# A change to a kernel

A Trainium2 kernel in raw Bass. Each change is traced through the code before it is run; then its result is given, and at the end why.

## The inputs

From the reference program:

~~~python
kernel_name = 'mk_hybrid_d2_jaxref_r8_b9fbe5'
~~~

The reference program's inputs, by name, type and shape:

~~~text
L0_attn_a_x: float32 [16, 256, 128]
L0_attn_a_ln_w: float32 [128]
L0_attn_a_ln_b: float32 [128]
L0_attn_a_w_qkv: float32 [128, 192]
L0_attn_a_w_out: float32 [64, 128]
L0_attn_b_Wg: float32 [128, 128]
L0_attn_b_Wc: float32 [128, 128]
L0_attn_b_w1: float32 [128, 128]
L0_attn_b_w2: float32 [128, 128]
L0_attn_b_w3: float32 [128, 128]
L0_attn_b_ln_w: float32 [128]
L0_attn_b_ffn_w: float32 [128]
L0_ffn_router_w: float32 [160, 128]
L0_ffn_expert_bias: float32 [160]
L0_ffn_w_gate: float32 [160, 64, 128]
L0_ffn_w_down: float32 [160, 128, 64]
L0_ffn_w_gate_shared: float32 [64, 128]
L0_ffn_w_down_shared: float32 [128, 64]
L1_attn_a_W_in: float32 [128, 512]
L1_attn_a_b_in: float32 [512]
L1_attn_a_conv_w: float32 [256, 1, 4]
L1_attn_a_conv_b: float32 [256]
L1_attn_a_A: float32 [256, 16]
L1_attn_a_C: float32 [256, 16]
L1_attn_a_Dp: float32 [256]
L1_attn_a_W_out: float32 [256, 128]
L1_attn_a_b_out: float32 [128]
L1_attn_b_wq: float32 [128, 128]
L1_attn_b_wk: float32 [128, 128]
L1_attn_b_wv: float32 [128, 128]
L1_attn_b_wo: float32 [128, 128]
L1_ffn_W_r: float32 [128, 128]
L1_ffn_W_k: float32 [128, 128]
L1_ffn_W_v: float32 [128, 128]
L1_ffn_mu_r: float32 [128]
L1_ffn_mu_k: float32 [128]
~~~

## The kernel

This version passes the check below. Parts that the changes do not touch are left out, as marked.

~~~python
from contextlib import ExitStack
import concourse.bass as bass
from concourse import mybir
F32 = mybir.dt.float32
BF16 = mybir.dt.bfloat16
I32 = mybir.dt.int32
ACT = mybir.ActivationFunctionType
ALU = mybir.AluOpType
AX = mybir.AxisListType
P = 128
D = 128
SEQ = 256
# ... lines 13 to 22 left out
HROWS = 64
NEG = -1.0e30
START = 2
class Signal:
    def __init__(self, nc, ctx, name, per=1, steps=STEPS, start=START):
        self.sem = ctx.enter_context(nc.semaphore(name))
        self.per, self.steps, self.start = per, steps, start
    def at(self, run, i, c=None):
        return i * self.per + (self.start + run * self.steps * self.per + (self.per if c is None else c))
# ... lines 32 to 36 left out
def program(nc, a):
    ctx = ExitStack()
    with ctx:
# ... lines 40 to 42 left out
        def signal(name, per=1, steps=STEPS, start=START):
            s = Signal(nc, ctx, name, per, steps, start)
            signals.append(s)
            return s
        def semaphore(name):
            return ctx.enter_context(nc.semaphore(name))
        psum = ctx.enter_context(nc.psum_tensor("psum", [P, 8, 512], F32))
        X = sb("X", [P, TILES, D])
        ident = sb("ident", [P, P])
# ... lines 52 to 66 left out
        def view(shape, dt=F32, at=None):
            n = 1
            for k in shape[1:]:
                n *= k
            words = n if dt in (F32, I32) else (n + 1) // 2
            o = used[0] if at is None else at
            used[0] = o + words
            assert used[0] <= ARENA, used[0]
            v = arena[0:shape[0], o:o + words]
            if dt != F32:
                v = v.bitcast(dt)
            if len(shape) > 2:
                names = [f"d{k}" for k in range(len(shape) - 1)]
                v = v.rearrange("p (" + " ".join(names) + ") -> p " + " ".join(names),
                                **{m: k for m, k in zip(names[1:], shape[2:])})
            return v
# ... lines 83 to 103 left out
        for t, n in ((ident, "ident"), (identb, "identb"), (mask_kq, "mask_kq"), (mask_qk, "mask_qk")):
# ... lines 105 to 116 left out
        def stand(eng):
            eng.sem_inc(stood, 1)
        def inverse_deviations(pool, i, r, second=None):
            pool.wait_ge(f_mv.sem, f_mv.at(r, i))
            stand(pool)
            scale, offset = (1.0, EPS) if second is None else (1.0 + second, EPS * second)
            pool.tensor_scalar(rstd[:], mv[:, :, 1], scale, offset, ALU.mult, ALU.add).then_inc(f_rstd.sem, 1)
            pool.wait_ge(f_rstd.sem, f_rstd.at(r, i, 1))
            stand(pool)
# ... lines 126 to 159 left out
        a_qt = signal("a_qt", 2, start=START + 2)
        a_kt = signal("a_kt", 2, start=START + 2)
        a_sc = signal("a_sc", 4, start=START + 4)
        a_exp = signal("a_exp", 4)
        a_av = signal("a_av", 4, start=START + 4)
# ... lines 165 to 168 left out
        def cos_vector(dve, layer):
# ... lines 170 to 172 left out
            def squares(s):
                dve.wait_ge(a_qkv.sem, a_qkv.at(0, s))
                dve.tensor_tensor(SQ, QKV[:, :, 0:128], QKV[:, :, 0:128], ALU.mult).then_inc(a_sq.sem, 1)
                dve.wait_ge(a_sq.sem, a_sq.at(0, s))
                dve.tensor_reduce(SS, SQ.rearrange("p t (h d) -> p t h d", d=DH), AX.X, ALU.add).then_inc(a_ss.sem, 1)
            def normal(s):
# ... lines 179 to 182 left out
                for k in range(2):
                    dve.tensor_tensor(
                        QN[:, k], QKV[:, :, 64 * k:64 * k + 64].rearrange("p t (h d) -> p t h d", d=DH),
                        RN[:, :, 8 * k:8 * k + 8].unsqueeze(3).broadcast_to([P, TPI, 8, DH]), ALU.mult).then_inc(link.sem, link.one())
# ... lines 187 to 197 left out
            def divide(i):
# ... lines 199 to 202 left out
                dve.tensor_tensor(OT, psum[:, 3, 0:256], REC, ALU.mult).then_inc(a_ot.sem, 1)
            def add(i):
                dve.wait_ge(a_y.sem, a_y.at(0, i))
                xs = X[:, bass.ds(i * TPI, TPI), :].rearrange("p t d -> p (t d)")
                dve.tensor_tensor(xs, psum[:, 0, :], xs, ALU.add).then_inc(a_x.sem, 1)
            def step(i, u, first=False, left=STEPS):
                if left >= 1:
                    normal(i + 1)
                if not first:
# ... lines 212 to 226 left out
            step(0, 0, first=True)
# ... lines 228 to 302 left out
        def cos_gpsimd(pool, layer):
# ... lines 304 to 309 left out
            def values(s, u):
                pool.wait_ge(a_qkv.sem, a_qkv.at(0, s))
                pool.wait_ge(a_av.sem, a_av.before(0, s - 1))
                stand(pool)
# ... lines 314 to 336 left out
        def head_scores(pe, bank, kt, qt, k):
            pe.matmul(psum[:, bank, 0:256], kt[0:k, 0:128], qt[0:k, :], start=True, stop=False, skip_group_check=True)
            pe.matmul(psum[:, bank, 256:384], kt[0:k, 128:256], qt[0:k, 128:256], start=False, stop=False, skip_group_check=True)
        def mask_scores(pe, bank):
            v = psum[:, bank, :].rearrange("p (a q) -> p a q", q=256)[:, :, 0:128]
            return pe.matmul(v, identb[:], mask_kq[:].unsqueeze(1).broadcast_to([P, 2, P]), start=False, stop=True, skip_group_check=True)
        def weigh_values(pe, n, vp, pr, between=None):
            for half in range(2):
                for kt in range(2):
                    if between is not None and half + kt:
                        between()
                    for r in range(4):
                        lo, hi = (0, 256) if kt == 0 else (128, 256)
                        mm = pe.matmul(psum[32 * r:32 * r + 32, 3, 256 * half + lo:256 * half + hi],
# ... lines 351 to 353 left out
                                       skip_group_check=True, tile_position=(0, 32 * r))
            return mm
        def cos_tensor(pe, layer):
            pe.wait_ge(constants, 17)
            def project(s):
# ... lines 359 to 361 left out
                for j in range(TPI):
                    mm = pe.matmul(psum[:, 1 + j // 2, 192 * (j % 2):192 * (j % 2) + 192], XT[:, P * j:P * j + P],
                                   w_qkv[:], start=True, stop=True, skip_group_check=True)
# ... lines 365 to 379 left out
            def scores(i, u, n):
# ... lines 381 to 384 left out
                for r in range(4):
                    b, h = r // 2, n + 4 * (r % 2)
                    c, lo = h // 2, HROWS * (h % 2)
                    head_scores(pe, 4 + r, KT[lo:lo + HROWS, u, b, c], QT[lo:lo + HROWS, u, b, c], SPLIT)
# ... lines 389 to 397 left out
            def output(i):
                pe.wait_ge(a_ot.sem, a_ot.at(0, i))
                for b in range(2):
                    for t in range(2):
                        mm = pe.matmul(psum[:, 0, P * (2 * b + t):P * (2 * b + t) + P], OT[:, P * t:P * t + P],
                                       w_out[:, b, :], start=True, stop=True, skip_group_check=True)
                mm.then_inc(a_y.sem, 1)
            def step(i, u, first=False, left=STEPS):
                scores(i, u, 0)
                scores(i, u, 1)
                if not first:
# ... lines 409 to 432 left out
            step(0, 0, first=True)
# ... lines 434 to 452 left out
        def front_stats(dve, i, r):
            link = Order(f_link, r, i)
            for j in range(TPI):
                dve.bn_stats(stats[:, j, :], X[:, bass.ds(i * TPI + j, 1), :].rearrange("p a d -> p (a d)")).then_inc(link.sem, link.one())
            dve.wait_ge(link.sem, link.so_far())
            stand(dve)
# ... lines 459 to 464 left out
        def front_scale(dve, i, r, saved=None, saved_run=0):
# ... lines 466 to 469 left out
            for j in range(TPI):
                dve.tensor_scalar(XN[:, j, :], X[:, bass.ds(i * TPI + j, 1), :].rearrange("p a d -> p (a d)"),
                                  mv[:, j, 0:1], rstd[:, j:j + 1], ALU.subtract, ALU.mult).then_inc(f_xn.sem, 1)
# ... lines 473 to 475 left out
        def front_tensor(pe, i, r):
            pe.wait_ge(f_xn.sem, f_xn.at(r, i))
            pe.wait_ge(f_xt.sem, f_xt.before(r, i))
            for j in range(TPI):
                mm = pe.transpose(psum[:, 0, P * j:P * j + P], XN[:, j, :], ident[:])
# ... lines 481 to 509 left out
        def glru_vector(dve, layer):
# ... lines 511 to 517 left out
            def step(i, left=STEPS):
# ... lines 519 to 523 left out
                dve.tensor_tensor(BETA, psum[:, 2, :], BETA, ALU.mult).then_inc(link.sem, link.one())
                dve.wait_ge(link.sem, link.so_far())
                dve.wait_ge(g_y.sem, g_y.before(0, i))
                stand(dve)
                for b in range(2):
                    s = slice(SEQ * b, SEQ * b + SEQ)
                    dve.tensor_tensor_scan(HX[:, s], KEEP[:, s], BETA[:, s], 0.0, ALU.mult, ALU.add).then_inc(g_hx.sem, 1)
# ... lines 531 to 534 left out
                dve.scalar_tensor_tensor(HN, HX, ffn_w[:, 0:1], RMS, ALU.mult, ALU.mult).then_inc(g_hn.sem, 1)
                sums(1)
                dve.wait_ge(g_sig.sem, g_sig.at(0, i))
                dve.tensor_tensor(GATE, psum[:, 4, :], GATE, ALU.mult).then_inc(link.sem, link.one())
                dve.wait_ge(link.sem, link.so_far())
                dve.tensor_tensor(GATE, psum[:, 5, :], GATE, ALU.mult).then_inc(g_gate.sem, 1)
# ... lines 541 to 544 left out
                xs = X[:, bass.ds(i * TPI, TPI), :].rearrange("p t d -> p (t d)")
# ... lines 546 to 554 left out
        def glru_scalar(act, layer):
            r = front_run(layer)
            with act.Fori(0, STEPS) as i:
# ... lines 558 to 563 left out
                act.activation(BETA, psum[:, 1, :], ACT.Sigmoid).then_inc(g_beta.sem, 1)
                act.activation(KEEP, psum[:, 1, :], ACT.Sigmoid, scale=-1.0).then_inc(g_beta.sem, 1)
# ... lines 566 to 572 left out
                act.activation(GATE, psum[:, 4, :], ACT.Sigmoid).then_inc(g_sig.sem, 1)
# ... lines 574 to 576 left out
        def glru_tensor(pe, layer):
            r = front_run(layer)
            with pe.Fori(0, STEPS) as i:
# ... lines 580 to 590 left out
                for j in range(TPI):
                    s = slice(P * j, P * j + P)
                    pe.matmul(psum[:, 6, s], HX[:, s], ident[:], start=True, stop=False, skip_group_check=True)
                    mm = pe.matmul(psum[:, 6, s], GATE[:, s], w2_t[:], start=False, stop=True, skip_group_check=True)
# ... lines 595 to 613 left out
        def ffn_vector(dve, layer):
            r, run = front_run(layer), earlier(layer)
            dve.memset(XS[:, :, 0:1], 0.0).then_inc(h_zero, 1)
            dve.tensor_scalar(one_minus_mu[:], mu[:], -1.0, 1.0, ALU.mult, ALU.add).then_inc(h_zero, 1)
            def step(i, left=STEPS):
                last = left == 0
                link = Order(h_link, run, i)
                for m in range(2):
                    dve.wait_ge(h_prev.sem, h_prev.at(run, i, m + 1))
                    dve.scalar_tensor_tensor(MIX[:, m], XS[:, :, 1:SEQ + 1], mu[:, m:m + 1], MIX[:, m],
                                             ALU.mult, ALU.add).then_inc(h_mix.sem, 1)
# ... lines 625 to 631 left out
                dve.tensor_tensor(KK, KK, KK, ALU.mult).then_inc(h_k.sem, 1)
                dve.wait_ge(h_v.sem, h_v.at(run, i))
                dve.wait_ge(h_r.sem, h_r.at(run, i))
                dve.tensor_tensor(R_, psum[:, 3, :], R_, ALU.mult).then_inc(h_mul.sem, 1)
                dve.wait_ge(h_mul.sem, h_mul.at(run, i))
                xs = X[:, bass.ds(i * TPI, TPI), :].rearrange("p t d -> p (t d)")
# ... lines 638 to 647 left out
        def ffn_scalar(act, layer):
# ... lines 649 to 658 left out
            def step(i, last):
# ... lines 660 to 662 left out
                act.activation(R_, psum[:, 1, :], ACT.Sigmoid).then_inc(h_r.sem, 1)
# ... lines 664 to 733 left out
        def mamba_vector(dve, layer):
# ... lines 735 to 749 left out
            def convolve(i):
# ... lines 751 to 753 left out
                for k in range(TAPS):
                    if k:
                        dve.wait_ge(m_conv.sem, m_conv.at(0, i, 2 * k))
                    for e in range(E2):
                        if k == 0:
                            ins = dve.tensor_scalar(XCS[:, e], XP[:, e, :, 0:SEQ], conv_w[:, e, 0:1], conv_b[:, e:e + 1], ALU.mult, ALU.add)
                        else:
                            ins = dve.scalar_tensor_tensor(XCS[:, e], XP[:, e, :, k:k + SEQ], conv_w[:, e, k:k + 1], XCS[:, e], ALU.mult, ALU.add)
# ... lines 762 to 768 left out
            with dve.Fori(0, STEPS) as i:
# ... lines 770 to 772 left out
                for e in range(E2):
                    dve.scalar_tensor_tensor(ym(e), XC[:, e, bass.ds(i * W, W)], m_d[:, e:e + 1], psum[:, 1 + e, :], ALU.mult, ALU.add).then_inc(m_ym.sem, 1)
                for e in range(E2):
                    dve.wait_ge(m_ym.sem, m_ym.at(0, i, e + 1))
                    dve.tensor_tensor(ym(e), ym(e), Z[:, e, bass.ds(i * W, W)], ALU.mult).then_inc(m_ym.sem, 1)
                xt = X[:, bass.ds(i * TPI, TPI), :]
# ... lines 779 to 781 left out
                xs = X[:, bass.ds(i * TPI, TPI), :].rearrange("p t d -> p (t d)")
                dve.tensor_tensor(xs, psum[:, 3, :], xs, ALU.add).then_inc(m_x.sem, 1)
        m_xc = signal("m_xc")
        def mamba_scalar(act, layer):
            r = front_run(layer)
            act.wait_ge(m_zero, 1)
            def step(i):
# ... lines 789 to 797 left out
                for e in range(E2):
                    act.activation(Z[:, e, bass.ds(i * W, W)], psum[:, 1 + E2 + e, :], ACT.Sigmoid, bias=b_in[:, E2 + e:E2 + e + 1]).then_inc(m_xp.sem, 1)
                act.wait_ge(m_conv.sem, m_conv.at(0, i))
                act.activation(XC[:, :, bass.ds(i * W, W)], XCS.rearrange("p e b q -> p e (b q)"), ACT.Copy).then_inc(m_xc.sem, 1)
                act.wait_ge(m_u_ps.sem, m_u_ps.at(0, i))
                act.activation(U16[:, bass.ds(i * 2, 2), :], psum[0:STATE, 5, :].rearrange("p (b q) -> p b q", b=2), ACT.Copy).then_inc(m_u.sem, 1)
            def recur(g, first, last):
                for t in range(first, last):
# ... lines 806 to 821 left out
        def mamba_sync(sp, layer):
            def spread(g):
                sp.wait_ge(m_u.sem, m_u.at(0, (g + 1) * STEPS // 2 - 1))
                if g:
                    sp.wait_ge(m_spread, 16 * HALF)
                for s in range(HALF):
                    sp.dma_start(U[STATE * s:STATE * s + STATE, g, :], U16[:, HALF * g + s, :]).then_inc(m_spread, 16)
            def collect(g):
                sp.wait_ge(m_h[g], SEQ)
                for s in range(HALF):
                    sp.dma_start(H16[:, HALF * g + s, :], H[STATE * s:STATE * s + STATE, g, :]).then_inc(m_gather, 16)
# ... lines 833 to 835 left out
            sp.wait_ge(m_gather, 16 * HALF)
            collect(1)
        def mamba_tensor(pe, layer):
# ... lines 839 to 851 left out
            def output(i):
                pe.wait_ge(m_ym.sem, m_ym.before(0, i))
                for e in range(E2):
                    mm = pe.matmul(psum[:, 1 + e, :], m_ct[:, e, :], H16[:, bass.ds(i * 2, 2), :].rearrange("p b q -> p (b q)"), start=True, stop=True)
# ... lines 856 to 858 left out
                for j in range(TPI):
                    s = slice(P * j, P * j + P)
                    for e in range(E2):
                        mm = pe.matmul(psum[:, 3, s], YM[:, e, s], m_wo[:, e, :], start=(e == 0), stop=(e == E2 - 1), skip_group_check=True)
# ... lines 863 to 899 left out
        r_qt = signal("r_qt", 8, start=START + 8)
        r_kt = signal("r_kt", 4, start=START + 4)
# ... lines 902 to 904 left out
        r_sc = signal("r_sc", 8, start=START + 8)
        r_exp = signal("r_exp", 8, start=START + 8)
        r_av = signal("r_av", 8, start=START + 8)
# ... lines 908 to 912 left out
        def rope_vector(dve, layer):
# ... lines 914 to 916 left out
            def turn(s):
                link = Order(r_link, 0, s)
                dve.wait_ge(r_qkv.sem, r_qkv.at(0, s))
                for k in range(2):
# ... lines 921 to 923 left out
                    dve.tensor_tensor(RT[:, k].rearrange("p t h (u d) -> p t (h u) d", u=2), x, c, ALU.mult).then_inc(link.sem, link.one())
                    for h in range(2):
                        sn = sin[:, h].unsqueeze(2).broadcast_to([P, TPI, NH, DH // 2])
                        dve.tensor_tensor(RU[:, k, :, :, 4 * h:4 * h + 4], xh[:, :, :, 1 - h, :], sn, ALU.mult).then_inc(link.sem, link.one())
# ... lines 928 to 954 left out
            def divide(i, b):
# ... lines 956 to 960 left out
                dve.tensor_tensor(OT2[:, b], psum[:, 3, 0:256], REC2, ALU.mult).then_inc(r_ot.sem, 1)
# ... lines 962 to 966 left out
            def add(i):
                dve.wait_ge(r_y.sem, r_y.at(0, i))
                xs = X[:, bass.ds(i * TPI, TPI), :].rearrange("p t d -> p (t d)")
                dve.tensor_tensor(xs, psum[:, 0, :], xs, ALU.add).then_inc(r_x.sem, 1)
            def step(i, u, first=False, left=STEPS):
                if left >= 1:
                    largest(i + 1, range(0, 8))
                if not first:
# ... lines 975 to 996 left out
            step(0, 0, first=True)
# ... lines 998 to 1081 left out
        def rope_gpsimd(pool, layer):
# ... lines 1083 to 1091 left out
            def values(s, u):
                pool.wait_ge(r_qkv.sem, r_qkv.at(0, s))
                pool.wait_ge(r_av.sem, r_av.before(0, s - 1))
                stand(pool)
# ... lines 1096 to 1110 left out
        def rope_tensor(pe, layer):
            r = front_run(layer)
            pe.wait_ge(r_zero, 4)
            def project(s, j):
# ... lines 1115 to 1122 left out
                pe.matmul(psum[:, max(0, j - 1), 0:384], XT[:, P * j:P * j + P], w_qkvt[:], start=True, stop=True, skip_group_check=True).then_inc(r_qkv_ps.sem, 1)
# ... lines 1124 to 1146 left out
            def largest(s, u, heads):
                for m in heads:
# ... lines 1149 to 1154 left out
                    pe.matmul(psum[:, bank, 0:128], q[0:SPLIT, 0:128], kk[0:SPLIT, 0:128], start=True, stop=False, skip_group_check=True)
                    pe.matmul(psum[:, bank, 128:384], q[0:SPLIT, 128:256], kk[0:SPLIT, :], start=False, stop=False, skip_group_check=True)
                    v = psum[:, bank, 0:384].rearrange("p (a q) -> p a q", q=P)[:, 0:3:2, :]
                    pe.matmul(v, identb[:], mask_qk[:].unsqueeze(1).broadcast_to([P, 2, P]), start=False, stop=True, skip_group_check=True).then_inc(r_s1.sem, 1)
# ... lines 1159 to 1179 left out
            def output(i):
                pe.wait_ge(r_ot.sem, r_ot.at(0, i))
                for j in range(TPI):
                    mm = pe.matmul(psum[:, 0, P * j:P * j + P], OT2[:, j // 2, P * (j % 2):P * (j % 2) + P], w_ot[:],
                                   start=True, stop=True, skip_group_check=True)
                mm.then_inc(r_y.sem, 1)
            def step(i, u, first=False, left=STEPS):
# ... lines 1187 to 1193 left out
                for g in range(8):
# ... lines 1195 to 1197 left out
                    if g == 0 and not first:
# ... lines 1199 to 1234 left out
            step(0, 0, first=True)
# ... lines 1236 to 1244 left out
        INTER = 64
        ROUTED_SCALE = 2.5
        SLOT_TILES = -(-(TOK * TOPK // P + NE) // 8) * 8
        GROUP = 4
        GROUPS = SLOT_TILES // GROUP
        UNROLL = 4
        GSTEPS = GROUPS // UNROLL
        assert GROUPS % UNROLL == 0 and GROUPS <= P
        EW = INTER + D
        router_t = weight("router_t", [D, NE])
        e_bias = weight("e_bias", [P, NE])
        sh_gate = weight("sh_gate", [D, INTER])
        sh_down = weight("sh_down", [INTER, D])
        earlier_tokens = weight("earlier_tokens", [P, P], BF16)
        other_tokens = weight("other_tokens", [P, P], BF16)
        slot_tile = weight("slot_tile", [P, GROUP])
# ... lines 1261 to 1272 left out
        EXPERT_COL = sb("EXPERT_COL", [P, GROUP])
        EXPERT = sb("EXPERT", [1, GROUP, P], I32)
        used[0] = 0
        MASK = view([P, TILES, NE], BF16)
        COMB = view([P, TILES, NE])
        step_part = used[0]
        PROB = view([P, TPI, NE])
        REST = view([P, TPI, NE])
        SG = view([P, TPI * INTER])
        HE = view([P, TPI * INTER])
        HT = view([INTER, W])
        used[0] = step_part
        XNS = view([P, TPI, D])
        SLOTM = view([P, TPI, NE])
        JUNK = view([P, TOPK, NE], BF16)
        used[0] = step_part
        COUNT = view([P, NE], I32)
        NTILES = view([P, NE])
        INCL = view([P, NE])
        FIRST = view([P, NE])
        JUNK2 = view([P, GROUP, NE], BF16)
        used[0] = max(used[0], step_part + 2 * TPI * NE + 2 * TPI * INTER + W)
# ... lines 1295 to 1303 stand in the diff
        GATHERED = view([P, TPI, TOPK, D])
        cleared = semaphore("cleared")
        e_saved = signal("e_saved", 16)
        e_lg = signal("e_lg")
        e_logit = signal("e_logit", 2)
        e_prob = signal("e_prob")
        e_link = signal("e_link", 2 * TPI + 5)
        e_comb = signal("e_comb")
        e_mask = signal("e_mask")
        e_x = signal("e_x")
        e_h = signal("e_h")
        e_sg = signal("e_sg")
        e_he = signal("e_he")
        e_tr = signal("e_tr")
        e_ht = signal("e_ht")
        e_y = signal("e_y")
        e_cnt = signal("e_cnt")
        o_link = signal("o_link", 9, 1)
        o_row = signal("o_row", 1, 1)
        o_expert = signal("o_expert", 1, 1)
        s_xn = [signal(f"s_xn{j}", 16) for j in range(TPI)]
        s_a = signal("s_a", TPI)
        s_slotm = signal("s_slotm", TPI)
        s_s8 = signal("s_s8", TPI)
        s_idx = signal("s_idx", TPI)
        s_w = signal("s_w", TPI * TOPK)
# ... lines 1330 to 1344 stand in the diff
        g_w = signal("g_w", TPI)
        g_sum = signal("g_sum", TPI * TOPK, start=START + TPI * TOPK)
        def moe_vector(dve, layer):
            r, run = front_run(layer), earlier(layer)
            def route(i, last):
                if not last:
                    front_stats(dve, i + 1, r)
                dve.wait_ge(e_lg.sem, e_lg.at(run, i))
                dve.wait_ge(e_comb.sem, e_comb.before(run, i))
                for k in range(2):
                    dve.tensor_tensor(PROB[:, 2 * k:2 * k + 2, :], psum[:, 6 + k, 0:2 * NE].rearrange("p (t c) -> p t c", t=2),
                                      e_bias[:].unsqueeze(1).broadcast_to([P, 2, NE]), ALU.add).then_inc(e_logit.sem, 1)
                if not last:
                    front_scale(dve, i + 1, r, e_saved, run)
                dve.wait_ge(e_sg.sem, e_sg.at(run, i))
                dve.wait_ge(e_tr.sem, e_tr.before(run, i))
                dve.tensor_tensor(HE, psum[:, 1, 0:TPI * INTER], SG, ALU.mult).then_inc(e_he.sem, 1)
                link = Order(e_link, run, i)
                dve.wait_ge(e_prob.sem, e_prob.at(run, i))
                stand(dve)
                for j in range(TPI):
                    dve.max(M8[:, j], PROB[:, j]).then_inc(link.sem, link.one())
                dve.wait_ge(link.sem, link.so_far())
                stand(dve)
# ... lines 1369 to 1373 left out
                dve.tensor_scalar(MASK[:, bass.ds(i * TPI, TPI), :], REST, 0.0, None, ALU.is_lt).then_inc(e_mask.sem, 1)
# ... lines 1375 to 1377 left out
                dve.scalar_tensor_tensor(REST, REST, 0.0, PROB, ALU.is_lt, ALU.mult).then_inc(link.sem, link.one())
                dve.wait_ge(link.sem, link.so_far())
                dve.tensor_scalar(SUM[:], SUM[:], ROUTED_SCALE, None, ALU.mult).then_inc(link.sem, link.one())
                dve.wait_ge(link.sem, link.so_far())
                dve.tensor_tensor(COMB[:, bass.ds(i * TPI, TPI), :], REST, SUM[:].unsqueeze(2).broadcast_to([P, TPI, NE]), ALU.mult).then_inc(e_comb.sem, 1)
                dve.wait_ge(e_y.sem, e_y.at(run, i))
                xs = X[:, bass.ds(i * TPI, TPI), :].rearrange("p t d -> p (t d)")
# ... lines 1385 to 1402 left out
            dve.tensor_tensor_scan(INCL, ones_row[:], NTILES, 0.0, ALU.mult, ALU.add).then_inc(link.sem, link.one())
            dve.wait_ge(link.sem, link.so_far())
            dve.tensor_tensor(FIRST, INCL, NTILES, ALU.subtract).then_inc(link.sem, link.one())
            for q in range(GROUP):
                ins = dve.scalar_tensor_tensor(JUNK2[:, q], INCL, slot_tile[:, q:q + 1], ones_row[:], ALU.is_le, ALU.mult, accum_out=EXPERT_COL[:, q:q + 1])
# ... lines 1408 to 1410 left out
            dve.tensor_scalar(FIRST, FIRST, float(P), None, ALU.mult).then_inc(link.sem, link.one())
            dve.tensor_scalar(EXPERT_COL[:], EXPERT_COL[:], NE - 1.0, None, ALU.min).then_inc(link.sem, link.one())
            dve.wait_ge(o_row.sem, o_row.at(run, 0))
            dve.tensor_copy(EXPERT[:], psum[0:1, 4, :].rearrange("p (q g) -> p q g", q=GROUP)).then_inc(o_expert.sem, 1)
            link.close()
            def place(i, first):
                for j in range(TPI):
                    t = bass.ds(i * TPI + j, 1)
                    dve.wait_ge(s_a.sem, s_a.at(run, i, j + 1))
                    dve.scalar_tensor_tensor(SLOTM[:, j], psum[:, 2, 0:NE], 1.0, MASK[:, t, :].rearrange("p a e -> p (a e)"),
                                             ALU.add, ALU.mult).then_inc(s_slotm.sem, 1)
                    dve.wait_ge(s_slotm.sem, s_slotm.at(run, i, j + 1))
                    stand(dve)
                    dve.max(S8[:, j], SLOTM[:, j]).then_inc(s_s8.sem, 1)
                    dve.wait_ge(s_s8.sem, s_s8.at(run, i, j + 1))
                    if not first:
                        dve.wait_ge(s_rows[j].sem, s_rows[j].before(2 * run, i))
                    dve.tensor_scalar(SLOTS_NOW[:, j], S8[:, j], -1.0, None, ALU.add).then_inc(s_idx.sem, 1)
                    dve.tensor_scalar(SLOTS[:, t, :].rearrange("p a k -> p (a k)"), S8[:, j], -1.0, None, ALU.add)
                    dve.wait_ge(s_w.sem, s_w.at(run, i, TOPK * j))
                    for k in range(TOPK):
                        dve.scalar_tensor_tensor(JUNK[:, k], SLOTM[:, j], S8[:, j, k:k + 1], COMB[:, t, :].rearrange("p a e -> p (a e)"),
                                                 ALU.is_equal, ALU.mult, accum_out=W8[:, j, k:k + 1]).then_inc(s_w.sem, 1)
                    dve.wait_ge(s_w.sem, s_w.at(run, i, TOPK * j + TOPK))
                    dve.tensor_copy(WEIGHTS[:, t, :].rearrange("p a k -> p (a k)"), W8[:, j]).then_inc(s_wk.sem, 1)
            place(0, True)
            with dve.Fori(1, STEPS) as i:
# ... lines 1438 to 1461 stand in the diff
            dve.wait_ge(s_wk.sem, s_wk.end(run))
            for j in range(TPI):
                dve.tensor_copy(SLOTS_NOW[:, j], SLOTS[:, j]).then_inc(g_idx.sem, 1)
        def sum_rows(dve, i, run, last, tiles):
            for j in tiles:
                x = X[:, bass.ds(i * TPI + j, 1), :].rearrange("p a d -> p (a d)")
                if j == 0:
                    for t in range(TPI):
                        dve.tensor_copy(W8[:, t], WEIGHTS[:, bass.ds(i * TPI + t, 1), :].rearrange("p a k -> p (a k)")).then_inc(g_w.sem, 1)
                    dve.wait_ge(g_w.sem, g_w.at(run, i))
                dve.wait_ge(s_rows[j].sem, s_rows[j].at(2 * run + 1, i))
                if not last:
                    dve.tensor_copy(SLOTS_NOW[:, j], SLOTS[:, bass.ds((i + 1) * TPI + j, 1), :].rearrange("p a k -> p (a k)")).then_inc(g_idx.sem, 1)
                for k in range(TOPK):
                    if k:
                        dve.wait_ge(g_sum.sem, g_sum.at(run, i, TOPK * j + k))
                    dve.scalar_tensor_tensor(x, GATHERED[:, j, k], W8[:, j, k:k + 1], x, ALU.mult, ALU.add).then_inc(g_sum.sem, 1)
        def summed(dve, i, run):
            dve.wait_ge(g_sum.sem, g_sum.at(run, i))
            stand(dve)
        def gather(pool, run):
            with pool.Fori(0, STEPS) as i:
                for j in range(TPI):
                    pool.wait_ge(g_idx.sem, g_idx.at(run, i, j + 1))
                    pool.wait_ge(g_sum.sem, g_sum.at(run, i, TOPK * (j + 1 - TPI)))
                    stand(pool)
                    for k in range(TOPK):
                        pool.indirect_dma_start(out=GATHERED[:, j, k], out_offset=None, in_=slot_results,
                                                in_offset=bass.IndirectOffsetOnAxis(ap=SLOTS_NOW[:, j, k:k + 1], axis=0)).then_inc(s_rows[j].sem, 16)
        def moe_scalar(act, layer):
            r, run = front_run(layer), earlier(layer)
            def tokens(i):
                act.wait_ge(f_xt_ps.sem, f_xt_ps.at(r, i))
                act.wait_ge(e_h.sem, e_h.before(run, i))
                act.activation(XT[:], psum[:, 0, :], ACT.Copy).then_inc(f_xt.sem, 1)
            def route(i, last):
                act.wait_ge(e_h.sem, e_h.at(run, i))
                act.wait_ge(e_he.sem, e_he.before(run, i))
                act.activation(SG, psum[:, 1, 0:TPI * INTER], ACT.Sigmoid).then_inc(e_sg.sem, 1)
                act.wait_ge(e_logit.sem, e_logit.at(run, i))
                act.activation(PROB, PROB, ACT.Sigmoid).then_inc(e_prob.sem, 1)
                if not last:
                    tokens(i + 1)
                act.wait_ge(e_tr.sem, e_tr.at(run, i))
                act.wait_ge(e_y.sem, e_y.before(run, i))
                act.activation(HT, psum[0:INTER, 3, :], ACT.Copy).then_inc(e_ht.sem, 1)
            tokens(0)
            with act.Fori(0, STEPS - 1) as i:
                route(i, False)
            route(STEPS - 1, True)
            def transposed(g, p):
                act.wait_ge(c_tr.sem, c_tr.at(run, g, p + 1))
                act.wait_ge(c_h.sem, c_h.at(run, g, p - 1))
                act.activation(XSBT[:, p], psum[:, p % 2, :], ACT.Copy).then_inc(c_xt.sem, 1)
# ... lines 1516 to 1536 stand in the diff
                    store(g, p)
            for p in range(UNROLL):
                group(0, p, first=(p == 0))
            with act.Fori(1, GSTEPS - 1) as g:
                for p in range(UNROLL):
                    group(g, p)
            for p in range(UNROLL):
                group(GSTEPS - 1, p, left=UNROLL - 1 - p)
            store(GSTEPS - 1, UNROLL)
        def moe_gpsimd(pool, layer):
            r, run = front_run(layer), earlier(layer)
            with pool.Fori(0, STEPS) as i:
                inverse_deviations(pool, i, r)
            pool.wait_ge(cleared, 16)
            with pool.Fori(0, STEPS) as i:
                for j in range(TPI):
                    pool.wait_ge(s_idx.sem, s_idx.at(run, i, j + 1))
                    pool.wait_ge(s_xn[j].sem, s_xn[j].at(run, i))
                    stand(pool)
                    for k in range(TOPK):
                        pool.indirect_dma_start(out=slot_rows, out_offset=bass.IndirectOffsetOnAxis(ap=SLOTS_NOW[:, j, k:k + 1], axis=0),
                                                in_=XNS[:, j], in_offset=None).then_inc(s_rows[j].sem, 16)
            for j in range(TPI):
                pool.wait_ge(s_rows[j].sem, s_rows[j].end(2 * run))
            def load(g, p):
                pool.dma_start(XSB[:, p], rows_of_group(slot_rows, g * UNROLL + p)).then_inc(c_ld[p].sem, 16)
            for p in range(UNROLL):
                load(0, p)
            pool.wait_ge(o_expert.sem, o_expert.at(run, 0))
            for p in range(3):
                expert_weights(pool, 0, p, (3,))
            with pool.Fori(0, GSTEPS - 1) as g:
                for p in range(UNROLL):
                    pool.wait_ge(c_tr.sem, c_tr.at(run, g, p + 1))
                    stand(pool)
                    load(g + 1, p)
                    weights_ahead(pool, run, g, p, 3)
            for p in range(UNROLL - 3):
                weights_ahead(pool, run, GSTEPS - 1, p, 3)
            for p in range(UNROLL):
                pool.wait_ge(c_st[p].sem, c_st[p].end(run))
        def rows_of_group(dram, g):
            return dram[bass.ds(g * (GROUP * P), GROUP * P), :].rearrange("(q s) d -> s q d", q=GROUP)
# ... lines 1580 to 1586 stand in the diff
            expert_weights(eng, g + (p + 3) // UNROLL, (p + 3) % UNROLL, (q,))
        def moe_sync(sp, layer):
            r, run = front_run(layer), earlier(layer)
            with sp.Fori(0, STEPS) as i:
                sp.wait_ge(f_xn.sem, f_xn.at(r, i))
                sp.dma_start(normalised[bass.ds(i * W, W), :].rearrange("(t p) d -> p t d", p=P), XN[:]).then_inc(e_saved.sem, 16)
            sp.wait_ge(e_saved.sem, e_saved.end(run))
            sp.wait_ge(o_row.sem, o_row.at(run, 0))
            for j in range(TPI):
                sp.dma_start(XNS[:, j], normalised[P * j:P * j + P, :]).then_inc(s_xn[j].sem, 16)
            with sp.Fori(1, STEPS) as i:
                for j in range(TPI):
                    sp.wait_ge(s_rows[j].sem, s_rows[j].before(2 * run, i))
# ... lines 1600 to 1611 stand in the diff
            pe.matmul(psum[:, 2, 0:NE], ones[0:1, :], zeros[0:1, 0:NE], start=True, stop=True, skip_group_check=True)
            def count(i):
                pe.wait_ge(e_mask.sem, e_mask.at(run, i))
                for j in range(TPI):
                    mm = pe.matmul(psum[:, 2, 0:NE], onesb[:], MASK[:, bass.ds(i * TPI + j, 1), :].rearrange("p a e -> p (a e)"),
                                   start=False, stop=True, skip_group_check=True)
                mm.then_inc(e_cnt.sem, 1)
            def route(i, first, last):
                pe.wait_ge(f_xt.sem, f_xt.at(r, i))
                pe.wait_ge(e_logit.sem, e_logit.before(run, i))
                for j in range(TPI):
                    o = psum[:, 6 + j // 2, NE * (j % 2):NE * (j % 2) + NE]
                    mm = pe.matmul(o, XT[:, P * j:P * j + P], router_t[:], start=True, stop=True, skip_group_check=True)
                mm.then_inc(e_lg.sem, 1)
                pe.wait_ge(e_he.sem, e_he.before(run, i))
                for j in range(TPI):
                    mm = pe.matmul(psum[:, 1, INTER * j:INTER * j + INTER], XT[:, P * j:P * j + P], sh_gate[:], start=True, stop=True, skip_group_check=True)
                mm.then_inc(e_h.sem, 1)
                if not first:
                    count(i - 1)
                if not last:
                    front_tensor(pe, i + 1, r)
                pe.wait_ge(e_he.sem, e_he.at(run, i))
                pe.wait_ge(e_ht.sem, e_ht.before(run, i))
                stand(pe)
                for j in range(TPI):
                    mm = pe.transpose(psum[0:INTER, 3, P * j:P * j + P], HE[:, INTER * j:INTER * j + INTER], ident[:])
# ... lines 1639 to 1641 left out
                for j in range(TPI):
                    mm = pe.matmul(psum[:, 5, P * j:P * j + P], HT[:, P * j:P * j + P], sh_down[:], start=True, stop=True, skip_group_check=True)
                mm.then_inc(e_y.sem, 1)
            front_tensor(pe, 0, r)
            route(0, True, False)
            with pe.Fori(1, STEPS - 1) as i:
                route(i, False, False)
            route(STEPS - 1, False, True)
            count(STEPS - 1)
            pe.wait_ge(o_link.sem, o_link.at(run, 0))
            pe.matmul(psum[:, 2, 0:NE], ident[:], FIRST, start=True, stop=True, skip_group_check=True)
            pe.wait_ge(constants, 14)
            for q in range(GROUP):
                mm = pe.matmul(psum[0:1, 4, P * q:P * q + P], EXPERT_COL[:, q:q + 1], ident[:], start=True, stop=True, skip_group_check=True)
            mm.then_inc(o_row.sem, 1)
            with pe.Fori(0, STEPS) as i:
                for j in range(TPI):
                    m = MASK[:, bass.ds(i * TPI + j, 1), :].rearrange("p a e -> p (a e)")
                    pe.matmul(psum[:, 2, 0:NE], earlier_tokens[:], m, start=False, stop=True, skip_group_check=True).then_inc(s_a.sem, 1)
                    pe.wait_ge(s_slotm.sem, s_slotm.at(run, i, j + 1))
                    pe.matmul(psum[:, 2, 0:NE], other_tokens[:], m, start=False, stop=True, skip_group_check=True)
            def transposes(g, p):
                pe.wait_ge(c_ld[p].sem, c_ld[p].at(run, g))
                pe.wait_ge(c_xt.sem, c_xt.at(run, g, p - 1))
                for q in range(GROUP):
# ... lines 1667 to 1693 stand in the diff
            hidden(0, 0)
# ... lines 1695 to 1707 stand in the diff
        ENGINES = 4
        def begin(eng):
            eng.wait_ge(primed, 1)
            eng.wait_ge(loaded, 16 * (FIRST_WEIGHTS + 1))
        def barriers(layers):
            return sum(k != "moe" for k in LAYERS[:layers])
        def finish(eng, layer):
            eng.drain().then_inc(phase_done, 1)
            if layer == 0:
                eng.wait_ge(loaded_all, 16 * (len(weights) - FIRST_WEIGHTS))
            eng.wait_ge(phase_done, ENGINES * barriers(layer + 1))
        block = ctx.enter_context(nc.Block())
        @block.sync
        def _(sp):
            for s in signals:
                if s.start:
                    sp.sem_inc(s.sem, s.start)
            sp.sem_inc(primed, 1)
            for t, src in weights[:FIRST_WEIGHTS]:
                sp.dma_start(t[:], src).then_inc(loaded, 16)
            for t, src in weights[FIRST_WEIGHTS:]:
                sp.dma_start(t[:], src).then_inc(loaded_all, 16)
            sp.wait_ge(constants, 14)
            sp.dma_start(slot_rows.rearrange("(p r) d -> p (r d)", p=P).rearrange("p (n z) -> p n z", z=512),
                         zeros[:].unsqueeze(1).broadcast_to([P, SLOT_TILES * D // 512, 512])).then_inc(cleared, 16)
            moe_sync(sp, 1)
            moe_sync(sp, 3)
            mamba_sync(sp, 4)
            sp.wait_ge(phase_done, ENGINES * barriers(len(LAYERS)))
            sp.dma_start(a["out"].rearrange("(t p) d -> p t d", p=P), X[:]).then_inc(stored, 16)
            sp.wait_ge(stored, 16)
# ... lines 1739 to 1820 left out
def layout(inputs):
    import numpy as np
    contiguous = np.ascontiguousarray
    def of(layer):
        return lambda name: np.asarray(inputs[layer + "_" + name])
    out = {}
    w = of("L0_attn_a")
    out["x"] = w("x").reshape(TOK, D)
    out["w_qkv"] = w("w_qkv")
    out["ln_w"], out["ln_b"] = w("ln_w").reshape(D, 1), w("ln_b").reshape(D, 1)
    inner = w("w_out").shape[0]
    w_out = np.zeros((P, 2, D), np.float32)
    w_out[:inner, 0] = w_out[inner:, 1] = w("w_out")
    out["w_out"] = w_out
    w = of("L0_attn_b")
    for name, source in (("wg_t", "Wg"), ("wc_t", "Wc"), ("w1_t", "w1"), ("w2_t", "w2"), ("w3_t", "w3")):
        out[name] = contiguous(w(source).T)
    out["rms_w"], out["ffn_w"] = w("ln_w").reshape(D, 1), w("ffn_w").reshape(D, 1)
    w = of("L0_ffn")
    experts, width = w("w_gate").shape[:2]
    out["router_t"] = contiguous(w("router_w").T)
    out["e_bias"] = contiguous(np.broadcast_to(w("expert_bias").reshape(1, experts), (P, experts)))
# ... lines 1843 to 1849 stand in the diff
    out["other_tokens"] = (~earlier).astype(mybir.dt.np(BF16))
    out["slot_tile"] = np.arange(P * 4, dtype=np.float32).reshape(P, 4)
    w = of("L1_attn_a")
    out["w_in"] = w("W_in").reshape(D, 4, P)
    out["b_in"] = contiguous(w("b_in").reshape(4, P).T)
    out["conv_w"] = contiguous(w("conv_w").reshape(2, P, -1).transpose(1, 0, 2))
    out["conv_b"] = contiguous(w("conv_b").reshape(2, P).T)
    out["m_a"] = contiguous(w("A").reshape(2, P, -1).transpose(1, 0, 2))
    out["m_ct"] = contiguous(w("C").T.reshape(-1, 2, P))
    out["m_d"] = contiguous(w("Dp").reshape(2, P).T)
    out["m_wo"] = contiguous(w("W_out").reshape(2, P, D).transpose(1, 0, 2))
    out["m_bo"] = contiguous(np.broadcast_to(w("b_out").reshape(1, D), (P, D)))
    w = of("L1_ffn")
    for name, source in (("wr_t", "W_r"), ("wk_t", "W_k"), ("wv_t", "W_v")):
        out[name] = contiguous(w(source).T)
    out["mu"] = np.stack([w("mu_r"), w("mu_k")], 1)
    w = of("L1_attn_b")
    order = np.concatenate([np.arange(0, DH, 2), np.arange(1, DH, 2)])
    rows = (np.arange(D // DH)[:, None] * DH + order[None]).reshape(-1)
    out["w_qkvt"] = contiguous(np.concatenate([w("wq")[rows], w("wk")[rows], w("wv")], 0).T)
    out["w_ot"] = contiguous(w("wo").T)
    powers = np.arange(0, DH, 2, dtype=np.float32) / np.float32(DH)
    angles = np.outer(np.arange(SEQ, dtype=np.float32), 1.0 / np.float32(10000.0) ** powers).astype(np.float32)
# ... lines 1873 to 1875 left out
    out["ident"] = np.eye(P, dtype=np.float32)
# ... lines 1877 to 1881 left out
def kernel(**inputs):
# ... lines 1883 to 1893 left out
    return np.asarray(r.results[0]["out"]).reshape(NSEQ, SEQ, D)
~~~

## The check

Each version is built for the chip and then run in the instruction-level simulator with its race detector on. The run must end, and the outputs must be finite and agree with the reference within bounds. A version can fail by a data race, a semaphore race, a deadlock, NaN or inf, wrong values, a read of memory that it has not written, or a refusal by the build. The simulator fills memory that was never written with NaN and refuses most reads of bytes that still belong to an earlier tile.

## Change 1, to the kernel above

~~~diff
--- before.py
+++ after.py
@@ -1295,9 +1295,8 @@
         XSB = view([P, UNROLL, GROUP, D])
         EWB = view([P, UNROLL, GROUP, EW])
         XSBT = view([P, UNROLL, GROUP * P])
-        SGB = view([P, 2, GROUP * INTER])
-        HEB = view([P, 2, GROUP * INTER])
-        HTB = view([INTER, 2, GROUP * P])
+        SGB = view([P, 2, GROUP // 2 * P])
+        HEB = view([P, 2, GROUP // 2 * P])
         YSB = view([P, UNROLL, GROUP, D])
         assert used[0] <= GATHER_AT
         used[0] = GATHER_AT
@@ -1330,15 +1329,13 @@
         s_wk = signal("s_wk", TPI)
         s_rows = [signal(f"s_rows{j}", 16 * TOPK, start=0) for j in range(TPI)]
         c_ld = [signal(f"c_ld{p}", 16, GSTEPS, start=0) for p in range(UNROLL)]
-        c_ew = [[signal(f"c_ew{h}{p}", (32, 16, 16)[h], GSTEPS, start=(START, START, 0)[h]) for p in range(UNROLL)] for h in range(3)]
+        c_ew = [[signal(f"c_ew{h}{p}", (48, 16)[h], GSTEPS, start=(START, 0)[h]) for p in range(UNROLL)] for h in range(2)]
         c_st = [signal(f"c_st{p}", 16, GSTEPS) for p in range(UNROLL)]
         c_tr = signal("c_tr", UNROLL, GSTEPS)
         c_xt = signal("c_xt", UNROLL, GSTEPS)
         c_h = signal("c_h", UNROLL, GSTEPS)
         c_sg = signal("c_sg", UNROLL, GSTEPS)
         c_he = signal("c_he", UNROLL, GSTEPS)
-        c_htr = signal("c_htr", UNROLL, GSTEPS)
-        c_ht = signal("c_ht", UNROLL, GSTEPS)
         c_y = signal("c_y", UNROLL, GSTEPS)
         c_ysb = signal("c_ysb", UNROLL, GSTEPS)
         g_idx = signal("g_idx", TPI)
@@ -1438,24 +1435,20 @@
                 place(i, False)
             def silu(g, p):
                 dve.wait_ge(c_sg.sem, c_sg.at(run, g, p + 1))
-                dve.wait_ge(c_htr.sem, c_htr.at(run, g, p - 1))
-                dve.tensor_tensor(HEB[:, p % 2], psum[:, 2, 256 * (p % 2):256 * (p % 2) + 256], SGB[:, p % 2], ALU.mult).then_inc(c_he.sem, 1)
-            def evacuate(g, p):
-                dve.wait_ge(c_htr.sem, c_htr.at(run, g, p + 1))
                 dve.wait_ge(c_y.sem, c_y.at(run, g, p - 1))
-                dve.tensor_copy(HTB[:, p % 2], psum[0:INTER, 3 + p % 2, :]).then_inc(c_ht.sem, 1)
+                dve.tensor_tensor(HEB[:, p % 2], psum[:, 2 + 5 * (p % 2), 0:256], SGB[:, p % 2], ALU.mult).then_inc(c_he.sem, 1)
             def results(g, p):
                 dve.wait_ge(c_y.sem, c_y.at(run, g, p + 1))
                 dve.wait_ge(c_st[p].sem, c_st[p].before(run, g))
-                dve.tensor_copy(YSB[:, p], psum[:, 5 + p % 2, :].rearrange("p (q d) -> p q d", q=GROUP)).then_inc(c_ysb.sem, 1)
+                first = 3 + 2 * (p % 2)
+                dve.tensor_copy(YSB[:, p].rearrange("p (c h) d -> p h c d", h=2),
+                                psum[:, first:first + 2, 0:256].rearrange("p h (c d) -> p h c d", c=2)).then_inc(c_ysb.sem, 1)
             silu(0, 0)
             with dve.Fori(0, GSTEPS - 1) as g:
                 for p in range(UNROLL):
-                    evacuate(g, p)
                     silu(g + (p + 1) // UNROLL, (p + 1) % UNROLL)
                     results(g, p)
             for p in range(UNROLL):
-                evacuate(GSTEPS - 1, p)
                 if p < UNROLL - 1:
                     silu(GSTEPS - 1, p + 1)
                 results(GSTEPS - 1, p)
@@ -1516,21 +1509,16 @@
             def sigmoid(g, p):
                 act.wait_ge(c_h.sem, c_h.at(run, g, p + 1))
                 act.wait_ge(c_he.sem, c_he.at(run, g, p - 1))
-                act.activation(SGB[:, p % 2], psum[:, 2, 256 * (p % 2):256 * (p % 2) + 256], ACT.Sigmoid).then_inc(c_sg.sem, 1)
+                act.activation(SGB[:, p % 2], psum[:, 2 + 5 * (p % 2), 0:256], ACT.Sigmoid).then_inc(c_sg.sem, 1)
             def store(g, p):
                 act.wait_ge(c_ysb.sem, c_ysb.at(run, g, p))
                 act.dma_start(rows_of_group(slot_results, g * UNROLL + p - 1), YSB[:, (p - 1) % UNROLL]).then_inc(c_st[(p - 1) % UNROLL].sem, 16)
-            act.wait_ge(o_expert.sem, o_expert.at(run, 0))
-            for p in range(3):
-                expert_weights(act, 0, p, (2,))
             transposed(0, 0)
             transposed(0, 1)
             sigmoid(0, 0)
             def group(g, p, first=False, left=UNROLL):
                 if left >= 2:
                     transposed(g + (p + 2) // UNROLL, (p + 2) % UNROLL)
-                if left >= 3:
-                    weights_ahead(act, run, g, p, 2)
                 if left >= 1:
                     sigmoid(g + (p + 1) // UNROLL, (p + 1) % UNROLL)
                 if not first:
@@ -1580,7 +1568,7 @@
         def expert_weights(eng, g, p, tiles):
             for q in tiles:
                 e = eng.value_load(EXPERT[0:1, q, bass.ds(g * UNROLL + p, 1)], min_val=0, max_val=NE - 1)
-                eng.dma_start(EWB[:, p, q], a["expert_w"][bass.ds(e * P, P), :]).then_inc(c_ew[max(q - 1, 0)][p].sem, 16)
+                eng.dma_start(EWB[:, p, q], a["expert_w"][bass.ds(e * P, P), :]).then_inc(c_ew[q // 3][p].sem, 16)
         def weights_ahead(eng, run, g, p, q):
             eng.wait_ge(c_y.sem, c_y.at(run, g, p))
             stand(eng)
@@ -1600,12 +1588,12 @@
                     sp.dma_start(XNS[:, j], normalised[bass.ds(i * W + j * P, P), :]).then_inc(s_xn[j].sem, 16)
             sp.wait_ge(o_expert.sem, o_expert.at(run, 0))
             for p in range(UNROLL):
-                expert_weights(sp, 0, p, (0, 1))
+                expert_weights(sp, 0, p, (0, 1, 2))
             with sp.Fori(0, GSTEPS - 1) as g:
                 for p in range(UNROLL):
                     sp.wait_ge(c_y.sem, c_y.at(run, g, p + 1))
                     stand(sp)
-                    expert_weights(sp, g + 1, p, (0, 1))
+                    expert_weights(sp, g + 1, p, (0, 1, 2))
         def moe_tensor(pe, layer):
             r, run = front_run(layer), earlier(layer)
             pe.wait_ge(constants, 14)
@@ -1667,27 +1655,22 @@
                     mm = pe.transpose(psum[:, p % 2, P * q:P * q + P], XSB[:, p, q], ident[:])
                 mm.then_inc(c_tr.sem, 1)
             def hidden(g, p):
-                for h in range(3):
+                for h in range(2):
                     pe.wait_ge(c_ew[h][p].sem, c_ew[h][p].at(run, g))
                 pe.wait_ge(c_xt.sem, c_xt.at(run, g, p + 1))
                 pe.wait_ge(c_he.sem, c_he.at(run, g, p - 1))
                 for q in range(GROUP):
-                    o = 256 * (p % 2) + INTER * q
-                    mm = pe.matmul(psum[:, 2, o:o + INTER], XSBT[:, p, P * q:P * q + P], EWB[:, p, q, 0:INTER], start=True, stop=True, skip_group_check=True)
+                    o, lo = P * (q // 2), INTER * (q % 2)
+                    mm = pe.matmul(psum[lo:lo + INTER, 2 + 5 * (p % 2), o:o + P], EWB[:, p, q, 0:INTER], XSBT[:, p, P * q:P * q + P],
+                                   start=True, stop=True, skip_group_check=True, tile_position=(0, lo))
                 mm.then_inc(c_h.sem, 1)
-            def hidden_transposes(g, p):
+            def results(g, p):
                 pe.wait_ge(c_he.sem, c_he.at(run, g, p + 1))
-                pe.wait_ge(c_ht.sem, c_ht.at(run, g, p - 1))
-                stand(pe)
-                for q in range(GROUP):
-                    mm = pe.transpose(psum[0:INTER, 3 + p % 2, P * q:P * q + P], HEB[:, p % 2, INTER * q:INTER * q + INTER], ident[:])
-                mm.then_inc(c_htr.sem, 1)
-            def results(g, p):
-                pe.wait_ge(c_ht.sem, c_ht.at(run, g, p + 1))
                 pe.wait_ge(c_ysb.sem, c_ysb.at(run, g, p - 1))
                 for q in range(GROUP):
-                    mm = pe.matmul(psum[:, 5 + p % 2, P * q:P * q + P], HTB[:, p % 2, P * q:P * q + P],
-                                   EWB[0:INTER, p, q, INTER:EW], start=True, stop=True, skip_group_check=True)
+                    c, lo = P * (q // 2), INTER * (q % 2)
+                    mm = pe.matmul(psum[:, 3 + 2 * (p % 2) + q % 2, c:c + P], HEB[lo:lo + INTER, p % 2, c:c + P],
+                                   EWB[lo:lo + INTER, p, q, INTER:EW], start=True, stop=True, skip_group_check=True, tile_position=(lo, 0))
                 mm.then_inc(c_y.sem, 1)
             transposes(0, 0)
             transposes(0, 1)
@@ -1695,13 +1678,11 @@
             with pe.Fori(0, GSTEPS - 1) as g:
                 for p in range(UNROLL):
                     transposes(g + (p + 2) // UNROLL, (p + 2) % UNROLL)
-                    hidden_transposes(g, p)
                     hidden(g + (p + 1) // UNROLL, (p + 1) % UNROLL)
                     results(g, p)
             for p in range(UNROLL):
                 if p < UNROLL - 2:
                     transposes(GSTEPS - 1, p + 2)
-                hidden_transposes(GSTEPS - 1, p)
                 if p < UNROLL - 1:
                     hidden(GSTEPS - 1, p + 1)
                 results(GSTEPS - 1, p)
@@ -1843,7 +1824,7 @@
     out["sh_gate"], out["sh_down"] = contiguous(w("w_gate_shared").T), contiguous(w("w_down_shared").T)
     expert_w = np.zeros((experts, D, width + D), np.float32)
     expert_w[:, :, :width] = w("w_gate").transpose(0, 2, 1)
-    expert_w[:, :width, width:] = w("w_down").transpose(0, 2, 1)
+    expert_w[:, :width, width:] = expert_w[:, width:, width:] = w("w_down").transpose(0, 2, 1)
     out["expert_w"] = expert_w.reshape(experts * D, width + D)
     earlier = (np.arange(P)[:, None] < np.arange(P)[None, :])
     out["earlier_tokens"] = earlier.astype(mybir.dt.np(BF16))
~~~

### Trace

**Step 1. The hunks in order.**
- Arena: `SGB` and `HEB` become `[P, 2, GROUP // 2 * P]`, `HTB` goes, and `YSB` moves down.
- Signals: `c_ew` shrinks from three rows to two, with per (48, 16) and start (START, 0). `c_htr` and `c_ht` go.
- Vector: `evacuate` goes, `silu` reads bank 2 or 7, and `results` copies two banks.
- Scalar: `sigmoid` reads bank 2 or 7, and the tile-2 weight loads go with their `o_expert` wait.
- `expert_weights`: the index becomes `q // 3`.
- Sync: it loads tiles 0, 1 and 2.
- Tensor: `hidden` swaps operands and uses column tiles. `hidden_transposes` goes. `results` uses row tiles and banks 3 to 6.
- Layout: the down weights are stored in rows 0-63 and again in rows 64-127.

**Step 2. Arena.** `GROUP // 2 * P` is 256 and so is `GROUP * INTER`, so `SGB` and `HEB` keep their sizes. Removing `HTB` frees 2·512 = 1024 words, and `YSB` starts that much lower, still under `assert used[0] <= GATHER_AT`. `GATHERED` does not move, because `used[0] = GATHER_AT` resets the cursor. Could another layer's early write now hit `YSB` while a store reads it? The arena placement of the following layers is left out. The gather that feeds the next layer follows `pool.wait_ge(c_st[p].sem, c_st[p].end(run))`, and nothing printed shows an overlap.

**Step 3. The mathematics of `hidden`.** The stationary operand is `EWB[:, p, q, 0:INTER]`, K=128 and M=64. The moving operand is `XSBT[:, p, P*q:P*q+P]`, K=128 and N=128. The output is [64, 128], feature by token.
- q=0: partitions 0-63, columns 0-127.
- q=1: partitions 64-127, columns 0-127.
- q=2: partitions 0-63, columns 128-255.
- q=3: partitions 64-127, columns 128-255.

All of `[:, bank, 0:256]` is therefore written before `sigmoid` reads it. `tile_position=(0, lo)` agrees with the operands' start partition 0 and the output's start `lo`. Each matmul has `start=True` and nothing accumulates, so a cleared bit costs no data. The Trainium skill's PSUM page allows different column tiles into disjoint partitions of one bank.

**Step 4. The mathematics of `results`.** `HEB[lo:lo+64, p%2, c:c+P]` has K=64 features and M=128 tokens. Against `EWB[lo:lo+64, p, q, 64:192]` it gives [128 tokens, 128]. For q=1 and q=3 the weight rows are 64-127. Does anyone fill them? `expert_w[:, :width, width:] = expert_w[:, width:, width:] = ...` gives both slices shape (experts, 64, 128), since D=128 and width=64, and the DMA copies all P rows. Rows 64-127 therefore hold the down weights where zeros stood before.

**Step 5. Row tiles and banks.** The Trainium skill's PSUM page warns that two row tiles writing one bank at once collide. For even p, q=0 and q=2 (rows 0-63) write bank 3, and q=1 and q=3 (rows 64-127) write bank 4. For odd p the banks are 5 and 6. The term `+ q % 2` gives each row tile its own bank. The neighbours write elsewhere: `hidden` banks 2 or 7, transposes 0 or 1. Both operands start at `lo`, matching `(lo, 0)`.

**Step 6. Copy out.** With "(c h)" and h=2, tile q = 2c+h, so h = q%2 picks the bank and c = q//2 picks columns 128c. The source view "p h (c d) -> p h c d" has the same order: [P, 2, 2, 128] on both sides. The vector engine reads fp32 PSUM and writes SBUF, and the Trainium skill says one instruction may read several banks.

**Step 7. Weight semaphores.** Tiles 0, 1, 2 give q//3 = 0, all issued by sync: 3·16 = 48 per trip. Tile 3 gives index 1, issued by gpsimd: 16. The wait for g=0, run 0 is 2+48 = 50 on row 0 and 16 on row 1. For g=1 they are 98 and 32. Can loads for g+1 fill the count for g? Sync first waits `c_y.at(run, g, p + 1)`, which follows the `hidden(g, p)` that waited the full count. `weights_ahead` with q=3 waits `c_y.at(run, g, p)`, which is result p-1, and refills slot (p+3)%4, the slot of p-1. Each refill follows its last reader. Scalar no longer reads `EXPERT`, so its dropped `o_expert` wait protects nothing there: `transposed` depends on `c_tr`, and the tensor engine on `c_ld`.

**Step 8. Buffer reuse.** `silu(g, p)` overwrites `HEB[p%2]`, last read by `results` of p-2. `c_y.at(run, g, p - 1)` counts through p-2. At g=0, p=0 it is 2-1 = 1, already met. At g=1, p=0 it is 2+3 = 5, three results, so p=2 is done. `hidden(p)` reuses bank 2 or 7 after `c_he.at(..., p - 1)`, which is silu p-2, itself after sigmoid p-2 through `c_sg`. `sigmoid` guards `SGB` with the same count. `results` reuses its bank pair after `c_ysb.at(..., p - 1)`, the copy of p-2. No pair is left open.

**Step 9. Deadlock.** Tensor order for trip p: transposes(p+2), hidden(p+1), results(p). Vector order: silu(p+1), results(p). `hidden(p+1)` needs silu(p-1); `silu(p+1)` needs sigmoid(p+1) and result p-1; tensor `results(p)` needs silu(p) and the copy of p-2; the vector copy needs result p. Each dependency is an earlier item. First trip: hidden(0,0) and silu(0,0) precede the loops. Last trip, p=3: `results` needs silu(3), issued at p=2. Scalar's `transposed(p+2)` needs hidden(p), issued a trip before. No cycle appears.

**Step 10. Banks from the routing part.** Bank 7 is newly used here; its earlier logits were read by the vector engine before `e_logit`, and the tensor engine later waits `o_link`. Bank 4 held the `o_row` result, read by the copy that increments `o_expert`. `results(0, 0)` follows `c_ew`, whose loads waited `o_expert`. Bank 2's slot sums are read before `s_slotm`. Bank 3 was read by scalar before `e_ht`, and bank 5 by the vector engine after `e_y`; both come before `o_link`.

**Step 11. Builder legality.** fp32 matmuls with explicit half-array tile positions are the new form. Start partitions 0 and 64 are legal, and `head_scores` already uses 64-row operands at 64. The Trainium skill names no refusal.

**Step 12. Weighing.** No fault was found. The riskiest new access is the pair of row tiles in `results`, closed by `3 + 2 * (p % 2) + q % 2`. What remains is the unseen arena layout next to the moved `YSB`. The forecast is that the version passes.

Verdict before the run: it passes the check (chance of passing: 86 in 100).

### Result

The version passed the check.

## Why change 1 passed

A near version failed with a data race:

~~~text
PsumBankConflict: PSUM bank conflict (core 0): Activation READ(psum) and the earlier PE WRITE(psum) both use PSUM bank 2, partitions 0-31, and nothing orders them: the earlier instruction is PE instruction #1529 and engine Activation is only synchronized with PE instructions through #1522.
Prior Instruction I-11407 :  PE Matmult out=[dt.float32@psum_set+1408:[[4096, 64], [1, 128]]] in=[dt.float32@arena_set+15872:[[40704, 128], [1, 128]], dt.float32@arena_set+13184:[[40704, 128], [1, 64]]] start_tensor_calc=True stop_tensor_calc=True tile_size=(128, 64) tile_position=(0, 0) 
[cut]
~~~

From that version to this one:

~~~diff
--- before.py
+++ after.py
@@ -1437,5 +1437,5 @@
                 dve.wait_ge(c_sg.sem, c_sg.at(run, g, p + 1))
                 dve.wait_ge(c_y.sem, c_y.at(run, g, p - 1))
-                dve.tensor_tensor(HEB[:, p % 2], psum[:, 2, 256 * (p % 2):256 * (p % 2) + 256], SGB[:, p % 2], ALU.mult).then_inc(c_he.sem, 1)
+                dve.tensor_tensor(HEB[:, p % 2], psum[:, 2 + 5 * (p % 2), 0:256], SGB[:, p % 2], ALU.mult).then_inc(c_he.sem, 1)
             def results(g, p):
                 dve.wait_ge(c_y.sem, c_y.at(run, g, p + 1))
@@ -1510,5 +1510,5 @@
                 act.wait_ge(c_h.sem, c_h.at(run, g, p + 1))
                 act.wait_ge(c_he.sem, c_he.at(run, g, p - 1))
-                act.activation(SGB[:, p % 2], psum[:, 2, 256 * (p % 2):256 * (p % 2) + 256], ACT.Sigmoid).then_inc(c_sg.sem, 1)
+                act.activation(SGB[:, p % 2], psum[:, 2 + 5 * (p % 2), 0:256], ACT.Sigmoid).then_inc(c_sg.sem, 1)
             def store(g, p):
                 act.wait_ge(c_ysb.sem, c_ysb.at(run, g, p))
@@ -1661,6 +1661,6 @@
                 pe.wait_ge(c_he.sem, c_he.at(run, g, p - 1))
                 for q in range(GROUP):
-                    o, lo = 256 * (p % 2) + P * (q // 2), INTER * (q % 2)
-                    mm = pe.matmul(psum[lo:lo + INTER, 2, o:o + P], EWB[:, p, q, 0:INTER], XSBT[:, p, P * q:P * q + P],
+                    o, lo = P * (q // 2), INTER * (q % 2)
+                    mm = pe.matmul(psum[lo:lo + INTER, 2 + 5 * (p % 2), o:o + P], EWB[:, p, q, 0:INTER], XSBT[:, p, P * q:P * q + P],
                                    start=True, stop=True, skip_group_check=True, tile_position=(0, lo))
                 mm.then_inc(c_h.sem, 1)
~~~

The hazard is a bank conflict between `sigmoid(g, p)` and the next `hidden`. On the tensor queue, `hidden(p + 1)` waits, besides the counts of its inputs, only `c_he.at(run, g, p)`, which counts `silu` through p-1, so it may write while `sigmoid(p)` or `silu(p)` still reads. In the kernel before the change bank 2 held both halves, protected by `hidden_transposes(g, p)`, which stood before `hidden(p + 1)` and waited `c_he.at(run, g, p + 1)`. The change removes that block.

The line that keeps it right is the bank index `2 + 5 * (p % 2)`, in writer and both readers. Neighbouring trips use banks 2 and 7. The same bank returns two trips later, when `c_he` counts the earlier `silu`.

The near version kept one bank. Its message names a PE write at `psum_set+1408` = 2·512 + 384: bank 2, odd p, q=2. The Activation read is likely `sigmoid(0, 0)`: it knows PE through #1522, and four transposes plus three matmuls give #1529. The columns differ; the bank does not. The rule comes from the message and the skill's PSUM page, which guards by bank × quadrant, not address. The near version on a chip: not run.

The trace in hindsight. Step 8 decided it, though only half: it checks reuse of "bank 2 or 7" two trips later. It never asks what would happen if consecutive trips shared a bank, nor that the removed `hidden_transposes` carried the `c_he` wait that had allowed this. Step 12 names the row tiles as riskiest; the shown failure lies in the bank split instead. Step 11's "64-row operands" rests on `SPLIT`, whose value is left out, and step 2 on the left-out arena of later layers. The pass does not show the value of `SPLIT`; it settles that the tile positions build and, for the simulator only, that the moved `YSB` meets no conflict there.

To carry over. When a change deletes a stage from a software pipeline, list the waits that stage performed for later instructions on its engine, and check by PSUM bank, not by columns, whether the next trip's write can now meet this trip's reads.
